# A change to a kernel

A Trainium2 kernel in raw Bass. Each change is traced through the code before it is run; then its result is given, and at the end why.

## The inputs

From the reference program:

~~~python
kernel_name = 'mk_xattn_seq_d1_seqx_r4_74084b'
_drawn_inputs = setup_inputs
def setup_inputs(seed: int=0):
    np.random.seed(seed)
    _w = jnp.asarray
    def _rec_inputs():
        import jax
        import jax.numpy as jnp
        _rk = jax.random.key(seed)
        x = -0.0002928 + 1 * jax.random.normal(jax.random.fold_in(_rk, 1), (2, 512, 256), jnp.float32)
        _lenS = 512 - jax.random.randint(jax.random.fold_in(_rk, 7), (2,), 0, max(1, 512 // 4) + 1, jnp.int32)
        _lenS2 = 1024 - jax.random.randint(jax.random.fold_in(_rk, 8), (2,), 0, max(1, 1024 // 4) + 1, jnp.int32)
        _ctx_1024P = jax.random.normal(jax.random.fold_in(_rk, 11), (2, 16, 256), jnp.float32)
        _ctx_1024c = jax.random.dirichlet(jax.random.fold_in(_rk, 511), 0.3 * jnp.ones((16,), jnp.float32), (2, 1024))
        _ctx_1024t = jnp.einsum('bsk,bkd->bsd', _ctx_1024c, _ctx_1024P)
        _ctx_1024t = _ctx_1024t * jax.lax.rsqrt(jnp.mean(jnp.square(_ctx_1024t)) + 1e-12) * 0.953939
        ctx_1024 = -1.39393e-06 + 0.999914 * (_ctx_1024t + 0.3 * jax.random.normal(jax.random.fold_in(_rk, 611), (2, 1024, 256), jnp.float32))
        return (x, ctx_1024)
    x, ctx_1024 = _rec_inputs()
    def _L0_xattn_setup():
        import jax, jax.numpy as jnp
        import numpy as np
        B, Q, KV = (2, 512, 512)
        D_MODEL = 256
        N_HEADS = 16
        D_KV = 64
        EPS = 1e-06
        key = jax.random.key(seed)
        ks = jax.random.split(key, 7)
        s = 0.02
        return {'hidden_states': jax.random.normal(ks[0], (B, Q, D_MODEL), jnp.float32), 'key_value_states': jax.random.normal(ks[1], (B, KV, D_MODEL), jnp.float32), 'wq': jax.random.normal(ks[2], (D_MODEL, N_HEADS * D_KV), jnp.float32) * s, 'wk': jax.random.normal(ks[3], (D_MODEL, N_HEADS * D_KV), jnp.float32) * s, 'wv': jax.random.normal(ks[4], (D_MODEL, N_HEADS * D_KV), jnp.float32) * s, 'wo': jax.random.normal(ks[5], (N_HEADS * D_KV, D_MODEL), jnp.float32) * s, 'norm_w': jnp.ones((D_MODEL,), jnp.float32)}
    _L0_xattn_all = _L0_xattn_setup()
    _L0_xattn_in = {k: v for k, v in _L0_xattn_all.items() if k in ('wq', 'wk', 'wv', 'wo', 'norm_w')}
    del _L0_xattn_all
    return {'x': x, 'ctx_1024': ctx_1024, 'L0_xattn_wq': _L0_xattn_in['wq'], 'L0_xattn_wk': _L0_xattn_in['wk'], 'L0_xattn_wv': _L0_xattn_in['wv'], 'L0_xattn_wo': _L0_xattn_in['wo'], 'L0_xattn_norm_w': _L0_xattn_in['norm_w']}
def setup_inputs(seed=0):
    import zlib
    import numpy as np
    out = dict(_drawn_inputs(seed))
    spreads = {'L0_xattn_norm_w': (1.0, 0.6)}
    factors = {}
    for name, (base, spread) in spreads.items():
        noise = np.random.default_rng([zlib.crc32(name.encode()), seed]).standard_normal(out[name].shape)
        drawn = base * np.exp(spread * noise) if base else spread * noise
        out[name] = jnp.asarray(drawn.astype(out[name].dtype))
    for name, factor in factors.items():
        out[name] = (out[name] * factor).astype(out[name].dtype)
    return out
~~~

## The kernel

This version passes the check below. Parts that the changes do not touch are left out, as marked.

~~~python
import concourse.bass as bass
from concourse import mybir
from contextlib import ExitStack
def cross_attention_program(nc, x, ctx_in, wq, wk, wv, wo, norm_w, out):
    fp32 = mybir.dt.float32
    f32r = mybir.dt.float32r
    ALU = mybir.AluOpType
    ACT = mybir.ActivationFunctionType
    AX = mybir.AxisListType
    P = 128
    B, Q, D = x.shape
    KV = ctx_in.shape[1]
    INNER = wq.shape[1]
    DK = 64
    EPS = 1e-6
    NT = INNER // P
    NG = B * NT
    DC = D // P
    KT = KV // P
    QT = Q // P
    BANK = 512
# ... lines 22 to 27 stand in the diff
    ctx = ExitStack()
    with ctx:
        def sb(name, shape, dt):
            return ctx.enter_context(nc.sbuf_tensor(name, shape, dt))
        def sem(name):
            return ctx.enter_context(nc.semaphore(name))
        cT = sb("cT", [P, 2, DC, B * KV], f32r)
        xT = sb("xT", [P, 2, DC, B * Q], f32r)
        wT = sb("w_split", [P, 2, 2, DC, P], f32r)
        kst = sb("k_stacks", [P, 2, 2, 2, KV], f32r)
        qst = sb("q_stacks", [P, 2, 2, 2, Q], f32r)
        khl = sb("k_split", [P, 2, KV], f32r)
        qhl = sb("q_split", [P, 2, Q], f32r)
        ctxT = sb("ctxT", [P, B, NT, Q], fp32)
        probs = sb("probs", [P, NP, 2, Q], fp32)
        vals = sb("vals", [P, 2, KT, P], fp32)
        wraw = sb("w_raw", [P, 2, DC, P], fp32)
        acc = sb("acc", [P, 2, Q], fp32)
        accp = sb("acc_pool", [P, 2, Q], fp32)
        rec = sb("rec", [P, Q], fp32)
        xres = sb("xres", [P, NX, D], fp32)
        wo_raw = sb("wo_raw", [P, NT, D], fp32)
        osb = sb("osb", [P, 4, D], fp32)
        mask = sb("mask", [ROWS, ROWS, P], fp32)
        ident = sb("ident", [P, P], fp32)
        ones = sb("ones", [P, DK], fp32)
        nw = sb("nw", [P, DC], fp32)
        ssq = sb("ssq", [P, NX], fp32)
        rstd = sb("rstd", [P, NX], fp32)
        half = sb("minus_half", [P, NX], fp32)
        mpart = sb("mpart", [P, 2 * QT, KH_], fp32)
        mcol = sb("mcol", [P, 2 * QT], fp32)
        v_dram = nc.dram_tensor("v_scratch", [B * KV, INNER], fp32, kind="Internal").ap()
        craw = ctxT[:, 0, :, :].rearrange("p a (b d) -> p (a b) d", d=D)
        xn = ctxT[:, 1, 0:NX * D // Q, :].rearrange("p a (b d) -> p (a b) d", d=D)
        wv_raw = probs[:, 0:2].rearrange("p s j q -> p s (j q)")
        stage = probs[:, 2:4].rearrange("p s j q -> p (s j) q")
        wv_hl = [kst[:, 1, i].rearrange("p j k -> p (j k)").rearrange("p (c n) -> p c n", c=DC)
                 for i in range(2)]
        wo_hl = xT[:].rearrange("p h c t -> p h (c t)").rearrange("p h (n d) -> p h n d", d=D)
        o0 = cT[:].rearrange("p h c t -> p h (c t)").rearrange("p h (n q) -> p h n q", q=Q)
        o1_hi = kst[:, 0].rearrange("p s j k -> p (s j k)").rearrange("p (n q) -> p n q", q=Q)
        o1_lo = [qst[:, 0].rearrange("p s j q -> p (s j) q"),
# ... lines 71 to 75 left out
        ps = ctx.enter_context(nc.psum_tensor("ps", [P, 8, BANK], fp32))
        S = [ps[:, 0:2, :], ps[:, 2:4, :]]
        PV = ps[:, 4, :]
        AUX = [ps[:, 5, :], ps[:, 6, :], ps[:, 7, :]]
        ld_x = sem("ld_x")
        ld_c = [sem(f"ld_c{i}") for i in range(4)]
        ld_nw = sem("ld_nw")
        ld_wv = sem("ld_wv")
# ... lines 84 to 86 left out
        st_v = [sem(f"st_v{i}") for i in range(4)]
        st_o = [sem(f"st_o{i}") for i in range(4)]
        const = sem("const")
        sq_done = sem("sq_done")
        ms_done = sem("ms_done")
        rstd_done = sem("rstd_done")
        xn_done = sem("xn_done")
        tr_ready = sem("tr_ready")
        tr_hi = sem("tr_hi")
        tr_lo = sem("tr_lo")
# ... lines 97 to 99 left out
        w_lo = sem("w_lo")
        v_ready = sem("v_ready")
        v_act = sem("v_act")
        v_dve = sem("v_dve")
        aux_ready = sem("aux_ready")
        aux_free = sem("aux_free")
        hi_done = sem("hi_done")
        st_k0 = sem("st_k0")
        st_k1 = [sem(f"st_k1_{j}") for j in range(2)]
        st_q = [sem(f"st_q{j}") for j in range(2)]
        mcol_ready = sem("mcol_ready")
        s_ready = sem("s_ready")
        p_ready = sem("p_ready")
        pv_done = sem("pv_done")
        ctx_evac = sem("ctx_evac")
        norm_done = sem("norm_done")
        add_dve = sem("add_dve")
        add_pool = sem("add_pool")
        wo_hi = sem("wo_hi")
        wo_lo = sem("wo_lo")
        o_hi = sem("o_hi")
        o_lo = sem("o_lo")
        o_res = sem("o_res")
        zeroed = sem("zeroed")
        rows_k0 = sem("rows_k0")
        rows_k1 = sem("rows_k1")
        rows_q = sem("rows_q")
        PLAN = [
            [], [],
            [("den", 0)], [("k", 0)],
            [("max", 0), ("max", 1)], [("max", 2), ("max", 3)],
            [("max", 4), ("max", 5)], [("max", 6)],
            [("k", 1)], [("max", 7), ("max", 8)],
            [("max", 9), ("max", 10)], [("max", 11), ("max", 12)],
            [("max", 13), ("max", 14)], [("max", 15)],
            [], [("maxT", 0), ("q", 0)],
        ]
        def max_unit(i):
            return i // (QT * KH_), i // QT % KH_, i % QT
        PROJECTIONS = [("k", 0), ("k", 1), ("q", 0)]
        UNITS = [u for units in PLAN for u in units]
        PER = len(UNITS)
        def has(g, what):
            if not isinstance(g, int):
                return True
            return {"den": g >= 1, "k": g < NG - 2, "q": g < NG - 2, "max": g < NG - 1, "maxT": g < NG - 1}[what]
        def order(g):
# ... lines 147 to 153 stand in the diff
        def aux(g, what, i=0):
            if isinstance(g, int):
                n = before(g) + order(g).index((what, i))
                return AUX[n % 3], n
            n = before(2) - 2 * PER + UNITS.index((what, i))
            return AUX[n % 3], PER * g + n
        TAIL = before(NG - 1)
        def tail(i):
            return AUX[(TAIL + i) % 3], TAIL + i
# ... lines 163 to 168 stand in the diff
            with eng.Fori(1, NT - 2) as t:
                body(2 * t, 0, t)
                body(2 * t + 1, 1, t)
            body(NG - 4, 0, NT - 2)
            body(NG - 3, 1, NT - 2)
            body(NG - 2, 0, NT - 1)
            body(NG - 1, 1, NT - 1)
        def more_weights(t):
            return not isinstance(t, int) or t + 2 < NT
        def is_int(g, n):
            return isinstance(g, int) and g == n
        def is_last(g):
            return isinstance(g, int) and g == NG - 1
        def is_first(g):
            return isinstance(g, int) and g == 0
        POOL_ADDS = KT - 2
        STACKED = 2 * 16
        STACKED_K0 = 2 * STACKED
        SPLITS = [(0, n) for n in range(NT)] + [(1, n) for n in range(NT - 1)]
        block = ctx.enter_context(nc.Block())
        def w_columns(w, t):
            return w.rearrange("(c p) (n m) -> p c n m", p=P, m=P)[:, :, t, :]
        @block.sync
        def _(sp):
            def load_w(t):
                sp.dma_start(wraw[:, 0], w_columns(wq, t)).then_inc(ld_w, 16)
# ... lines 195 to 207 stand in the diff
            def stack_keys(r, j, k, done):
                rows, cols = slice(DK * j, DK * j + DK), slice(BANK * k, BANK * k + BANK)
                hi_twice = khl[rows, 0, cols].unsqueeze(1).to_broadcast([DK, 2, BANK])
                copy(kst[0:DK, r, :, j, cols], hi_twice, done)
                copy(kst[DK:P, r, 0, j, cols], khl[rows, 1, cols], done)
# ... lines 213 to 250 stand in the diff
                    sp.wait_ge(w_lo, t + 2)
                    load_w(t + 2)
                if has(g, "k"):
                    sp.wait_ge(s_ready, KT * g + KT // KH_)
                    stack_first_keys(r)
            iterations(sp, body)
            o_rows = out.rearrange("b (n p) d -> p (b n) d", p=P)
            for n in range(NX):
                sp.wait_ge(o_res, n + 1)
                sp.dma_start(o_rows[:, n], osb[:, n % 4]).then_inc(st_o[n % 4], 16)
            for i in range(4):
                sp.wait_ge(st_o[i], 16 * (NX // 4))
        @block.gpsimd
        def _(pool):
            nc.gpsimd.memset(ident[:], 0.0).then_inc(zeroed, 1)
            nc.gpsimd.memset(mask[:], 0.0).then_inc(zeroed, 1)
            pool.wait_ge(zeroed, 2)
            nc.gpsimd.affine_select(out=ident[:], in_=ident[:], compare_op=ALU.not_equal, fill=1.0, base=0,
                                    pattern=[[-1, P]], channel_multiplier=1).then_inc(const, 1)
            nc.gpsimd.affine_select(out=mask[:], in_=mask[:], compare_op=ALU.not_equal, fill=1.0, base=0,
# ... lines 271 to 276 stand in the diff
            pool.wait_ge(const, 4)
            nc.gpsimd.tensor_tensor(rstd[:], rstd[:], half[:], ALU.pow).then_inc(rstd_done, 1)
            pool.wait_ge(v_ready, 2 * NC)
            nc.gpsimd.memset(kst[DK:P, 1, 1].bitcast(fp32), 0.0).then_inc(rows_k1, 1)
            pool.wait_ge(rows_k1, 1)
            nc.gpsimd.memset(kst[DK:DK + ROWS, 1, 1].bitcast(fp32), -1.0).then_inc(rows_k1, 1)
            pool.wait_ge(rows_k1, 2)
            def body(g, r, t):
                pool.wait_ge(p_ready, KT * g + 2)
                if not is_first(g):
                    pool.wait_ge(add_dve, g)
                nc.gpsimd.tensor_tensor(accp[:], probs[:, 0], probs[:, 1], ALU.add).then_inc(add_pool, 1)
                for s in range(2, KT - 1):
                    pool.wait_ge(p_ready, KT * g + s + 1)
                    pool.wait_ge(add_pool, POOL_ADDS * g + s - 1)
                    nc.gpsimd.tensor_tensor(accp[:], accp[:], probs[:, s % NP], ALU.add).then_inc(add_pool, 1)
# ... lines 293 to 302 stand in the diff
            for u in range(2 * NC // 4):
# ... lines 304 to 316 stand in the diff
                nc.scalar.copy(wv_hl[0][:, c], wv_raw[:, c]).then_inc(wv_hi, 1)
            def hi(g, what, i=0):
                bank, u = aux(g, what, i)
                act.wait_ge(aux_ready, u + 1)
                if not (isinstance(g, int) and g == -2):
                    if (what, i) == ("k", 0):
                        act.wait_ge(st_k0, STACKED_K0 * (g + 2))
                    else:
                        for j in range(2):
# ... lines 326 to 346 stand in the diff
                if s >= NP or not first:
                    h = g if s >= NP else g - 1
                    if prev < KT - 1:
                        act.wait_ge(add_pool, POOL_ADDS * h + max(1, prev))
                    else:
                        act.wait_ge(add_dve, h + 1)
                nc.scalar.activation(probs[:, s % NP], S[s % 2], ACT.Exp).then_inc(p_ready, 1)
            def evacuate(g, r, t):
                act.wait_ge(pv_done, KT * g)
                nc.scalar.copy(ctxT[:, 1 - r, t + r - 1, :], PV).then_inc(ctx_evac, 1)
            def body(g, r, t):
                last = is_last(g)
                for s in range(KT):
                    exp(g, s)
                    if s == 0:
                        if not is_first(g):
                            evacuate(g, r, t)
                        if is_int(g, NG - 2):
                            act.wait_ge(ld_wo, 16)
                            nc.scalar.copy(wo_hl[:, 0], wo_raw[:]).then_inc(wo_hi, 1)
                    for what, i in PLAN[2 * s] + PLAN[2 * s + 1]:
                        if what in ("k", "q") and has(g, what):
                            hi(g, what, i)
                    if s == 7 and r == 1 and more_weights(t):
                        split_w_hi(t + 2)
                    if last and s >= 2:
                        for b, n in SPLITS[3 * (s - 2):3 * (s - 1)]:
                            o_hi_split(b, n)
            def o_hi_split(b, n):
                act.wait_ge(norm_done, 2 * n + b + 1)
                nc.scalar.copy(o_split(b, n)[0], ctxT[:, b, n, :]).then_inc(o_hi, 1)
            iterations(act, body)
            evacuate(NG, 0, NT)
# ... lines 380 to 389 stand in the diff
            for u in range(2 * NC // 4):
                grp, c = u // DC, u % DC
                cols = slice(BANK * grp, BANK * grp + BANK)
# ... lines 393 to 411 stand in the diff
                    dve.wait_ge(wv_hi, c + 1)
                    nc.vector.tensor_tensor(wv_hl[1][:, c], wv_raw[:, c], wv_hl[0][:, c].bitcast(fp32),
                                            ALU.subtract).then_inc(wv_lo, 1)
            split_wv_lo()
            def lo(g, what, i=0):
                bank, _ = aux(g, what, i)
                t = khl if what == "k" else qhl
                cols = slice(BANK * i, BANK * i + BANK)
                dve.wait_ge(hi_done, 3 * (g + 2) + PROJECTIONS.index((what, i)) + 1)
                nc.vector.tensor_tensor(t[:, 1, cols], bank, t[:, 0, cols].bitcast(fp32),
                                        ALU.subtract).then_inc(aux_free, 1)
            def reduce(g, i):
                bank, u = aux(g, "max", i)
                dve.wait_ge(aux_ready, u + 1)
                j, k, q = max_unit(i)
                nc.vector.reduce_max(mpart[:, QT * j + q, k:k + 1], bank, AX.X).then_inc(aux_free, 1)
            def combine(g):
                dve.wait_ge(aux_free, aux(g, "max", NMAX - 1)[1] + 1)
                nc.vector.reduce_max(mcol[:], mpart[:], AX.X).then_inc(mcol_ready, 1)
            def spread(g, r):
                bank, u = aux(g, "maxT")
                dve.wait_ge(aux_ready, u + 1)
# ... lines 434 to 457 stand in the diff
                dve.wait_ge(add_pool, POOL_ADDS * (g + 1))
                nc.vector.tensor_tensor(acc[:], accp[:], probs[:, (KT - 1) % NP], ALU.add).then_inc(add_dve, 1)
            def invert(unit):
                bank, u = unit
                dve.wait_ge(aux_ready, u + 1)
                nc.vector.reciprocal(rec[:], bank).then_inc(aux_free, 1)
            def normalise(g, inverted, b, n):
                dve.wait_ge(ctx_evac, g)
                dve.wait_ge(aux_free, inverted)
                nc.vector.tensor_tensor(ctxT[:, b, n, :], ctxT[:, b, n, :], rec[:], ALU.mult).then_inc(norm_done, 1)
            def o_lo_split(b, n):
                dve.wait_ge(o_hi, b * NT + n + 1)
                h, l = o_split(b, n)
                nc.vector.tensor_tensor(l, ctxT[:, b, n, :], h.bitcast(fp32), ALU.subtract).then_inc(o_lo, 1)
            def residual(n, unit):
                bank, u = unit
                dve.wait_ge(aux_ready, u + 1)
                if n >= 4:
                    dve.wait_ge(st_o[n % 4], 16 * (n // 4))
                nc.vector.tensor_tensor(osb[:, n % 4], bank[:, 0:D], xres[:, n], ALU.add).then_inc(o_res, 1)
            def body(g, r, t):
                last = is_last(g)
                if not is_first(g):
                    add(g - 1)
                if r == 0 and not is_first(g) and more_weights(t - 1):
                    split_w_lo(t + 1)
                for s in range(KT):
                    for what, i in PLAN[2 * s] + PLAN[2 * s + 1]:
                        if not has(g, what):
                            continue
                        if what == "max":
                            reduce(g, i)
                            if i == NMAX - 1:
                                combine(g)
                        elif what == "den":
                            unit = tail(DEN_PREV) if last else aux(g, "den")
                            invert(unit)
                        elif what == "maxT":
                            spread(g, 1 - r)
                        else:
                            lo(g, what, i)
                    if s == 2 and not is_first(g):
                        normalise(g, unit[1] + 1, 1 - r, t + r - 1)
                    if s == 3 and is_int(g, NG - 2):
                        dve.wait_ge(wo_hi, 1)
                        nc.vector.tensor_tensor(wo_hl[:, 1], wo_raw[:], wo_hl[:, 0].bitcast(fp32),
                                                ALU.subtract).then_inc(wo_lo, 1)
                    if last and s == 3:
                        for n in range(NT):
                            o_lo_split(0, n)
                        for n in range(NT - 1):
                            o_lo_split(1, n)
            iterations(dve, body)
            add(NG - 1)
            for i in range(WO0, TAIL_UNITS):
                if i == DEN_LAST:
                    invert(tail(i))
                    normalise(NG, DENS_FREE, 1, NT - 1)
                    o_lo_split(1, NT - 1)
                else:
                    residual(i - WO0 - (i > DEN_LAST), tail(i))
        @block.tensor
# ... lines 520 to 539 stand in the diff
            def split_product(bank, lhs, rhs, chunks):
                terms = [(h, l, c) for c in range(chunks) for h, l in ((0, 0), (0, 1), (1, 0))]
                for i, (h, l, c) in enumerate(terms):
                    last = mm(bank, lhs(h, c), rhs(l, c), start=(i == 0), stop=(i == len(terms) - 1))
                return last
            def project(g, what, i, b):
                bank, u = aux(g, what, i)
                aux_wait(u)
                m = 1 if what == "k" else 0
                src, col = (cT, KV * b + BANK * i) if what == "k" else (xT, Q * b)
                split_product(bank, lambda h, c: wT[:, h, m, c], lambda h, c: src[:, h, c, col:col + BANK],
                              DC).then_inc(aux_ready, 1)
            def wait_stacks(g, i):
                j, k, q = max_unit(i)
                if q == 0 and k == 0:
                    pe.wait_ge(st_q[j], STACKED * (g + 2))
                    if j == 0:
                        pe.wait_ge(st_k0, STACKED_K0 * (g + 2))
                elif q == 0:
                    pe.wait_ge(st_k1[j], STACKED * (g + 2))
            def approx_scores(g, r, i):
                bank, u = aux(g, "max", i)
                j, k, q = max_unit(i)
                wait_stacks(g, i)
                aux_wait(u)
                mm(bank, qst[:, r, 0, j, P * q:P * q + P], kst[:, r, 0, j, BANK * k:BANK * k + BANK],
                   start=True, stop=True).then_inc(aux_ready, 1)
            def max_rows(g):
                bank, u = aux(g, "maxT")
                pe.wait_ge(mcol_ready, g + 2)
                aux_wait(u)
                nc.tensor.transpose(bank[0:ROWS, 0:P], mcol[:], ident[:]).then_inc(aux_ready, 1)
            def scores(g, r, s):
                buf = S[s % 2]
                if not (is_first(g) and s < 2):
                    pe.wait_ge(p_ready, KT * g + s - 1)
                keys = slice(P * s, P * s + P)
                for j in range(2):
                    mm(buf[:, j], kst[:, r, 0, j, keys], qst[:, r, 0, j], start=True, stop=False)
                if s == 0:
                    pe.wait_ge(aux_free, aux(g - 1, "maxT")[1] + 1)
                    if is_first(g):
                        pe.wait_ge(rows_k0, 2)
                    if isinstance(g, int) and g == 1:
                        pe.wait_ge(rows_k1, 2)
                for j in range(2):
                    last = mm(buf[:, j], kst[:, r, 1, j, keys], qst[:, r, 1, j], start=False, stop=True)
                last.then_inc(s_ready, 1)
            def values(g, r, s, t):
                pe.wait_ge(p_ready, KT * g + s + 1)
                if s == 0:
                    pe.wait_ge(ld_v[r], 16 * (t + 1))
                    if not is_first(g):
                        pe.wait_ge(ctx_evac, g)
                for j in range(2):
                    rows = slice(DK * j, DK * j + DK)
                    last = mm(PV[rows, :], vals[:, r, s, rows], probs[:, s % NP, j],
                              start=(s == 0), stop=(s == KT - 1))
                last.then_inc(pv_done, 1)
            def denominators(g, unit):
                bank, u = unit
                pe.wait_ge(add_dve, g)
                if isinstance(g, int) and g == NG:
                    tail_wait(DEN_LAST)
                else:
                    aux_wait(u)
                for j in range(2):
                    last = mm(bank[DK * j:DK * j + DK, :], ones[:], acc[:, j], start=True, stop=True)
                last.then_inc(aux_ready, 1)
            def tail_wait(i):
                if i - 3 <= DEN_PREV:
                    pe.wait_ge(aux_free, TAIL + i - 2)
                elif i - 3 == DEN_LAST:
                    pe.wait_ge(aux_free, DENS_FREE)
                else:
                    pe.wait_ge(o_res, i - 3 - WO0 + 1 - (i - 3 > DEN_LAST))
            def output(n, i):
                bank, _ = tail(i)
                tail_wait(i)
                b, rows = n // QT, slice(P * (n % QT), P * (n % QT) + P)
# ... lines 620 to 629 stand in the diff
                rows = slice(P * (v % NC), P * (v % NC) + P)
# ... lines 631 to 642 stand in the diff
                def units(todo):
                    for what, i in todo:
                        if not has(g, what):
                            continue
                        if what == "max":
                            approx_scores(g, 1 - r, i)
                        elif what == "maxT":
                            max_rows(g)
                        elif what == "den":
                            denominators(g, tail(DEN_PREV) if is_last(g) else aux(g, "den"))
                        else:
                            pe.wait_ge(w_lo, t + 2)
                            project(g, what, i, r)
                for s in range(KT):
                    scores(g, r, s)
                    units(PLAN[2 * s])
                    if s > 0:
                        values(g, r, s - 1, t)
                    elif not is_first(g):
                        values(g - 1, 1 - r, KT - 1, t + r - 1)
                    units(PLAN[2 * s + 1])
            iterations(pe, body)
            values(NG - 1, 1, KT - 1, NT - 1)
            pe.wait_ge(wo_lo, 1)
            pe.wait_ge(o_lo, NT)
            for i in range(WO0, TAIL_UNITS):
                if i == DEN_LAST:
                    denominators(NG, tail(i))
                    continue
                n = i - WO0 - (i > DEN_LAST)
                if n == QT:
                    pe.wait_ge(o_lo, 2 * NT)
                output(n, i)
_INS = ['x', 'ctx_1024', 'L0_xattn_wq', 'L0_xattn_wk', 'L0_xattn_wv', 'L0_xattn_wo', 'L0_xattn_norm_w']
def kernel(**inputs):
    import numpy as _np
    import concourse.bacc as _bacc
    from concourse import mybir as _mybir
    from concourse.bass_utils import run_bass_kernel_spmd as _run
    nc = _bacc.Bacc("TRN2", target_bir_lowering=False, num_devices=1)
    arrays, args = {}, []
# ... lines 684 to 691 left out
~~~

## The check

Each version is built for the chip and then run in the instruction-level simulator with its race detector on. The run must end, and the outputs must be finite and agree with the reference within bounds. A version can fail by a data race, a semaphore race, a deadlock, NaN or inf, wrong values, a read of memory that it has not written, or a refusal by the build. The simulator fills memory that was never written with NaN and refuses most reads of bytes that still belong to an earlier tile.

## Change 1, to the kernel above

~~~diff
--- before.py
+++ after.py
@@ -22,6 +22,8 @@
     KH_ = KV // BANK
     NX = B * Q // P
     NC = B * KV // P
+    XU = NX * DC // 4
+    CU = NC * DC // 4
     NP = 4
     ROWS = 2 * QT
     NMAX = 2 * QT * KH_
@@ -147,7 +149,7 @@
             if g == -2:
                 return PROJECTIONS
             if g == -1:
-                return [("max", i) for i in range(NMAX)] + [("maxT", 0)] + PROJECTIONS
+                return [("max", i) for i in range(NMAX)] + [("k", 0), ("k", 1), ("maxT", 0), ("q", 0)]
             return [u for u in UNITS if has(g, u[0])]
         def before(g):
             return sum(len(order(h)) for h in range(-2, g))
@@ -163,6 +165,14 @@
         DEN_PREV, WO0, DEN_LAST = 0, 1, 3
         TAIL_UNITS = 1 + NX + 1
         DENS_FREE = TAIL + 2
+        AFTER_V = [[] for _ in range(2 * NC)]
+        AFTER_V[3] = [("norm", 0)]
+        for i in range(XU):
+            AFTER_V[4 + i] = [("xT", i)]
+        AFTER_V[8] = [("q", -2)]
+        for i in range(NMAX):
+            AFTER_V[13 + i] = [("max", i)]
+        AFTER_V[29] = [("k", -1)]
         def iterations(eng, body):
             body(0, 0, 0)
             body(1, 1, 0)
@@ -195,13 +205,13 @@
                 sp.dma_start(wraw[:, 1], w_columns(wk, t)).then_inc(ld_w, 16)
             x_rows = x.rearrange("b (n p) d -> p (b n) d", p=P)
             c_rows = ctx_in.rearrange("b (n p) d -> p (b n) d", p=P)
-            sp.dma_start(xres[:], x_rows).then_inc(ld_x, 16)
             for i in range(4):
                 sp.dma_start(craw[:, 4 * i:4 * i + 4], c_rows[:, 4 * i:4 * i + 4]).then_inc(ld_c[i], 16)
+            load_w(0)
+            sp.dma_start(wv_raw, wv.rearrange("(c p) n -> p c n", p=P)).then_inc(ld_wv, 16)
+            sp.dma_start(xres[:], x_rows).then_inc(ld_x, 16)
             with nc.allow_non_contiguous_dma(reason="256 scales, one per partition and chunk"):
                 sp.dma_start(nw[:], norm_w.rearrange("(c p) -> p c", p=P)).then_inc(ld_nw, 16)
-            load_w(0)
-            sp.dma_start(wv_raw, wv.rearrange("(c p) n -> p c n", p=P)).then_inc(ld_wv, 16)
             sp.dma_start(wo_raw[:], wo.rearrange("(n p) d -> p n d", p=P)).then_inc(ld_wo, 16)
             def copy(dst, src, done):
                 sp.dma_start(dst.bitcast(fp32), src.bitcast(fp32)).then_inc(done, 16)
@@ -213,38 +223,53 @@
             def stack_first_keys(r):
                 for j in range(2):
                     stack_keys(r, j, 0, st_k0)
+            def stack_queries(r, j):
+                rows = slice(DK * j, DK * j + DK)
+                copy(qst[DK:P, r, 0, j], qhl[rows, 0], st_q[j])
+                copy(qst[0:DK, r, :, j], qhl[rows], st_q[j])
             def stack_rest(r):
                 for j in range(2):
-                    rows = slice(DK * j, DK * j + DK)
-                    copy(qst[DK:P, r, 0, j], qhl[rows, 0], st_q[j])
-                    copy(qst[0:DK, r, :, j], qhl[rows], st_q[j])
+                    stack_queries(r, j)
                     stack_keys(r, j, 1, st_k1[j])
             def load_v(g, r, t):
                 src = v_dram.rearrange("(b k p) (n m) -> p b k n m", p=P, k=KT, m=P)[:, r, :, t, :]
                 sp.dma_start(vals[:, r], src).then_inc(ld_v[r], 16)
-            sp.wait_ge(aux_free, aux(-2, "q")[1] + 1)
-            stack_first_keys(0)
-            stack_rest(0)
-            sp.wait_ge(w_lo, 1)
-            load_w(1)
             v_rows = v_dram.rearrange("(n p) (h c) -> p n h c", p=P, c=BANK)
             for v in range(2 * NC):
                 sp.wait_ge(v_act if v % 2 == 0 else v_dve, v // 2 + 1)
                 sp.dma_start(v_rows[:, v % NC, v // NC], stage[:, v % 4]).then_inc(st_v[v % 4], 16)
-            for i in range(4):
-                sp.wait_ge(st_v[i], 16 * (2 * NC // 4))
-            load_v(0, 0, 0)
+                if v == 3:
+                    sp.wait_ge(aux_free, aux(-2, "k", 1)[1] + 1)
+                    stack_first_keys(0)
+                if v == 5:
+                    for j in range(2):
+                        stack_keys(0, j, 1, st_k1[j])
+                if v == 7:
+                    sp.wait_ge(w_lo, 1)
+                    load_w(1)
+                if v == 9:
+                    sp.wait_ge(aux_free, aux(-2, "q")[1] + 1)
+                    for j in range(2):
+                        stack_queries(0, j)
+                if v == NC + 4:
+                    for i in range(4):
+                        sp.wait_ge(st_v[i], 16 * (NC // 4))
+                    load_v(0, 0, 0)
             def body(g, r, t):
                 if is_last(g):
                     return
-                sp.wait_ge(aux_free, aux(g - 1, "q")[1] + 1)
                 if is_first(g):
                     sp.wait_ge(v_ready, 2 * NC)
+                    sp.wait_ge(aux_free, aux(-1, "k", 1)[1] + 1)
                     stack_first_keys(1)
-                else:
+                sp.wait_ge(aux_free, aux(g - 1, "q")[1] + 1)
+                if not is_first(g):
                     sp.wait_ge(s_ready, KT * (g - 1) + KT if r == 0 else KT * g)
                 stack_rest(1 - r)
-                if not is_first(g):
+                if is_first(g):
+                    for i in range(4):
+                        sp.wait_ge(st_v[i], 16 * (2 * NC // 4))
+                else:
                     sp.wait_ge(pv_done, KT * g)
                 load_v(g + 1, 1 - r, t + r)
                 if r == 0 and more_weights(t):
@@ -271,6 +296,13 @@
                                     pattern=[[-1, ROWS], [0, P]], channel_multiplier=1).then_inc(const, 1)
             nc.gpsimd.memset(ones[:], 1.0).then_inc(const, 1)
             nc.gpsimd.memset(half[:], -0.5).then_inc(const, 1)
+            pool.wait_ge(const, 4)
+            nc.gpsimd.memset(kst[DK:P, 0, 1].bitcast(fp32), 0.0).then_inc(rows_k0, 1)
+            pool.wait_ge(rows_k0, 1)
+            nc.gpsimd.memset(kst[DK:DK + ROWS, 0, 1].bitcast(fp32), -1.0).then_inc(rows_k0, 1)
+            pool.wait_ge(rows_k0, 2)
+            nc.gpsimd.memset(qst[DK:P, :, 1].bitcast(fp32), 0.0).then_inc(rows_q, 1)
+            pool.wait_ge(rows_q, 1)
             pool.wait_ge(sq_done, NX)
             nc.gpsimd.tensor_scalar(rstd[:], ssq[:], 1.0 / D, EPS, ALU.mult, ALU.add).then_inc(ms_done, 1)
             pool.wait_ge(ms_done, 1)
@@ -293,10 +325,6 @@
             iterations(pool, body)
         @block.scalar
         def _(act):
-            act.wait_ge(ld_x, 16)
-            for n in range(NX):
-                nc.scalar.activation(xn[:, n], xres[:, n], ACT.Square,
-                                     accum_out=ssq[:, n:n + 1]).then_inc(sq_done, 1)
             def split_w_hi(t):
                 act.wait_ge(ld_w, 32 * (t + 1))
                 nc.scalar.copy(wT[:, 0], wraw[:]).then_inc(w_hi, 1)
@@ -304,13 +332,6 @@
                 grp, c = u // DC, u % DC
                 act.wait_ge(tr_ready, u + 1)
                 nc.scalar.copy(cT[:, 0, c, BANK * grp:BANK * grp + BANK], ps[:, u % 4, :]).then_inc(tr_hi, 1)
-            act.wait_ge(ld_nw, 16)
-            for u in range(2 * NX // 4):
-                grp, c = u // DC, u % DC
-                n = u + 2 * NC // 4
-                act.wait_ge(tr_ready, n + 1)
-                nc.scalar.activation(xT[:, 0, c, BANK * grp:BANK * grp + BANK], ps[:, n % 4, :], ACT.Copy,
-                                     scale=nw[:, c:c + 1]).then_inc(tr_hi, 1)
             split_w_hi(0)
             act.wait_ge(ld_wv, 16)
             for c in range(DC):
@@ -326,21 +347,41 @@
                             act.wait_ge((st_k1 if what == "k" else st_q)[j], STACKED * (g + 2))
                 dst = khl[:, 0, BANK * i:BANK * i + BANK] if what == "k" else qhl[:, 0, :]
                 nc.scalar.copy(dst, bank).then_inc(hi_done, 1)
-            for what, i in PROJECTIONS:
-                hi(-2, what, i)
-            for v in range(0, 2 * NC, 2):
-                act.wait_ge(v_ready, v + 1)
-                if v >= 4:
-                    act.wait_ge(st_v[v % 4], 16 * (v // 4))
-                nc.scalar.copy(stage[:, v % 4], ps[:, v % 4, :]).then_inc(v_act, 1)
-            for what, i in PROJECTIONS:
-                hi(-1, what, i)
+            for i in range(KH_):
+                hi(-2, "k", i)
+            act.wait_ge(ld_x, 16)
+            for n in range(NX):
+                nc.scalar.activation(xn[:, n], xres[:, n], ACT.Square,
+                                     accum_out=ssq[:, n:n + 1]).then_inc(sq_done, 1)
+            def xT_hi(u):
+                grp, c = u // DC, u % DC
+                act.wait_ge(tr_ready, CU + u + 1)
+                nc.scalar.activation(xT[:, 0, c, BANK * grp:BANK * grp + BANK], PV, ACT.Copy,
+                                     scale=nw[:, c:c + 1]).then_inc(tr_hi, 1)
+            for v in range(2 * NC):
+                if v % 2 == 0:
+                    act.wait_ge(v_ready, v + 1)
+                    if v >= 4:
+                        act.wait_ge(st_v[v % 4], 16 * (v // 4))
+                    nc.scalar.copy(stage[:, v % 4], ps[:, v % 4, :]).then_inc(v_act, 1)
+                for what, i in AFTER_V[v]:
+                    if what == "xT":
+                        if i == 0:
+                            act.wait_ge(ld_nw, 16)
+                        xT_hi(i)
+                    elif what == "q":
+                        hi(i, "q")
+                    elif what == "k":
+                        for h in range(KH_):
+                            hi(i, "k", h)
+            hi(-1, "q")
             split_w_hi(1)
-            for i in range(4):
-                act.wait_ge(st_v[i], 16 * (2 * NC // 4))
             def exp(g, s):
                 act.wait_ge(s_ready, KT * g + s + 1)
                 first = is_first(g)
+                if first and s == 2:
+                    for i in range(4):
+                        act.wait_ge(st_v[i], 16 * (2 * NC // 4))
                 if s >= 4 or not first:
                     act.wait_ge(pv_done, KT * g + s - 3)
                 prev = s - NP if s >= NP else s - NP + KT
@@ -380,10 +421,6 @@
             o_hi_split(1, NT - 1)
         @block.vector
         def _(dve):
-            nc.vector.memset(kst[DK:P, 0, 1].bitcast(fp32), 0.0).then_inc(rows_k0, 1)
-            dve.wait_ge(rows_k0, 1)
-            nc.vector.memset(kst[DK:DK + ROWS, 0, 1].bitcast(fp32), -1.0).then_inc(rows_k0, 1)
-            nc.vector.memset(qst[DK:P, :, 1].bitcast(fp32), 0.0).then_inc(rows_q, 1)
             def split_w_lo(t):
                 dve.wait_ge(w_hi, t + 1)
                 nc.vector.tensor_tensor(wT[:, 1], wraw[:], wT[:, 0].bitcast(fp32), ALU.subtract).then_inc(w_lo, 1)
@@ -393,19 +430,6 @@
                 dve.wait_ge(tr_hi, u + 1)
                 nc.vector.tensor_tensor(cT[:, 1, c, cols], ps[:, u % 4, :], cT[:, 0, c, cols].bitcast(fp32),
                                         ALU.subtract).then_inc(tr_lo, 1)
-                if u == 3:
-                    dve.wait_ge(rstd_done, 1)
-                    for n in range(NX):
-                        nc.vector.tensor_scalar(xn[:, n], xres[:, n], rstd[:, n:n + 1], None,
-                                                ALU.mult).then_inc(xn_done, 1)
-            for u in range(2 * NX // 4):
-                grp, c = u // DC, u % DC
-                n = u + 2 * NC // 4
-                cols = slice(BANK * grp, BANK * grp + BANK)
-                dve.wait_ge(tr_hi, n + 1)
-                nc.vector.scalar_tensor_tensor(out=xT[:, 1, c, cols], in0=ps[:, n % 4, :], scalar=nw[:, c:c + 1],
-                                               in1=xT[:, 0, c, cols].bitcast(fp32), op0=ALU.mult,
-                                               op1=ALU.subtract).then_inc(tr_lo, 1)
             split_w_lo(0)
             def split_wv_lo():
                 for c in range(DC):
@@ -434,24 +458,42 @@
                 dst = qst[DK:DK + ROWS, r, 1].rearrange("p j (n q) -> p (j n) q", q=P)
                 src = bank[0:ROWS, 0:P].unsqueeze(1).to_broadcast([ROWS, ROWS, P])
                 nc.vector.tensor_tensor(dst, src, mask[:], ALU.mult).then_inc(aux_free, 1)
-            for what, i in PROJECTIONS:
-                lo(-2, what, i)
-            i = 0
+            for i in range(KH_):
+                lo(-2, "k", i)
+            def xT_lo(u):
+                grp, c = u // DC, u % DC
+                cols = slice(BANK * grp, BANK * grp + BANK)
+                dve.wait_ge(tr_hi, CU + u + 1)
+                nc.vector.scalar_tensor_tensor(out=xT[:, 1, c, cols], in0=PV, scalar=nw[:, c:c + 1],
+                                               in1=xT[:, 0, c, cols].bitcast(fp32), op0=ALU.mult,
+                                               op1=ALU.subtract).then_inc(tr_lo, 1)
             for v in range(2 * NC):
-                if v >= NC and i < NMAX:
-                    reduce(-1, i)
-                    i += 1
                 if v % 2 == 1:
                     dve.wait_ge(v_ready, v + 1)
                     if v >= 4:
                         dve.wait_ge(st_v[v % 4], 16 * (v // 4))
                     nc.vector.tensor_copy(stage[:, v % 4], ps[:, v % 4, :]).then_inc(v_dve, 1)
-            combine(-1)
+                for what, i in AFTER_V[v]:
+                    if what == "norm":
+                        dve.wait_ge(rstd_done, 1)
+                        for n in range(NX):
+                            nc.vector.tensor_scalar(xn[:, n], xres[:, n], rstd[:, n:n + 1], None,
+                                                    ALU.mult).then_inc(xn_done, 1)
+                    elif what == "xT":
+                        xT_lo(i)
+                    elif what == "q":
+                        lo(i, "q")
+                    elif what == "max":
+                        reduce(-1, i)
+                        if i == NMAX - 1:
+                            combine(-1)
+                    else:
+                        for h in range(KH_):
+                            lo(i, "k", h)
             dve.wait_ge(const, 4)
             dve.wait_ge(rows_q, 1)
             spread(-1, 0)
-            for what, i in PROJECTIONS:
-                lo(-1, what, i)
+            lo(-1, "q")
             split_w_lo(1)
             def add(g):
                 dve.wait_ge(p_ready, KT * (g + 1))
@@ -520,20 +562,17 @@
         def _(pe):
             mm = nc.tensor.matmul
             pe.wait_ge(const, 1)
-            for u in range(2 * (NC + NX) // 4):
-                if u < 2 * NC // 4:
-                    src, grp, c = craw, u // DC, u % DC
-                    pe.wait_ge(ld_c[grp], 16)
-                else:
-                    src, grp, c = xn, (u - 2 * NC // 4) // DC, u % DC
-                    pe.wait_ge(xn_done, NX)
+            def transposes(src, bank, u):
+                for i in range(4):
+                    last = nc.tensor.transpose(bank[:, P * i:P * i + P],
+                                               src[:, 4 * (u // DC) + i, P * (u % DC):P * (u % DC) + P], ident[:])
+                last.then_inc(tr_ready, 1)
+            for u in range(CU):
+                pe.wait_ge(ld_c[u // DC], 16)
                 if u >= 4:
                     pe.wait_ge(tr_lo, u - 3)
-                for i in range(4):
-                    last = nc.tensor.transpose(ps[:, u % 4, P * i:P * i + P],
-                                               src[:, 4 * grp + i, P * c:P * c + P], ident[:])
-                last.then_inc(tr_ready, 1)
-            pe.wait_ge(tr_lo, 2 * (NC + NX) // 4)
+                transposes(craw, ps[:, u % 4, :], u)
+            pe.wait_ge(tr_lo, CU)
             def aux_wait(u):
                 if not (isinstance(u, int) and u < 3):
                     pe.wait_ge(aux_free, u - 2)
@@ -620,10 +659,9 @@
                 split_product(bank[:, 0:D], lambda h, c: o_split(b, c)[h][:, rows], lambda l, c: wo_hl[:, l, c],
                               NT).then_inc(aux_ready, 1)
             pe.wait_ge(w_lo, 1)
-            for what, i in PROJECTIONS:
-                project(-2, what, i, 0)
+            for i in range(KH_):
+                project(-2, "k", i, 0)
             pe.wait_ge(wv_lo, DC)
-            i = 0
             for v in range(2 * NC):
                 if v >= 4:
                     pe.wait_ge(v_act if v % 2 == 0 else v_dve, (v - 4) // 2 + 1)
@@ -631,12 +669,21 @@
                 cols = slice(BANK * (v // NC), BANK * (v // NC) + BANK)
                 split_product(ps[:, v % 4, :], lambda h, c: cT[:, h, c, rows], lambda l, c: wv_hl[l][:, c, cols],
                               DC).then_inc(v_ready, 1)
-                if v >= NC and i < NMAX:
-                    approx_scores(-1, 0, i)
-                    i += 1
+                for what, i in AFTER_V[v]:
+                    if what == "xT":
+                        pe.wait_ge(xn_done, NX)
+                        pe.wait_ge(tr_lo, CU + i)
+                        transposes(xn, PV, i)
+                    elif what == "q":
+                        pe.wait_ge(tr_lo, CU + XU)
+                        project(i, "q", 0, 0)
+                    elif what == "max":
+                        approx_scores(-1, 0, i)
+                    elif what == "k":
+                        for h in range(KH_):
+                            project(i, "k", h, 1)
             max_rows(-1)
-            for what, i in PROJECTIONS:
-                project(-1, what, i, 1)
+            project(-1, "q", 0, 1)
             pe.wait_ge(v_act, NC)
             pe.wait_ge(v_dve, NC)
             def body(g, r, t):
~~~

### Trace

1. Hunks in diff order.
 - Constants XU and CU.
 - `order(-1)` now puts ("k",0),("k",1) before maxT.
 - The `AFTER_V` schedule is new.
 - SP initial loads are reordered.
 - SP gains `stack_queries`. The first stacks, `load_w(1)` and `load_v(0,0,0)` move inside the V store loop. Waits in body(0) are rearranged.
 - Pool takes the zero and -1 rows of kst slot 0 and the zero rows of qst (rows_k0, rows_q).
 - ACT: Square moves after hi(-2,k). xT high parts now read PV (bank 4). Projections are interleaved. The st_v wait moves into exp(0,2).
 - DVE: the memsets go. norm, xT_lo, q, max and k are interleaved.
 - PE: transposes are factored out, x is transposed into PV, and projections are interleaved.

2. Constants. DC=2, NX=8, NC=16, KH_=2, QT=4, NT=8, NG=16, KT=8, NMAX=16, so XU=4 and CU=8. AFTER_V has 32 entries: 3 norm, 4..7 xT, 8 q(-2), 13..28 max 0..15, 29 k(-1). No entry overwrites another, and 28 < 32.

3. Do aux unit numbers match issue order on each engine?
 - Units: g=-2 gives 0,1,2. g=-1 gives max 3..18, k0 19, k1 20, maxT 21, q 22. `before(0)` stays 23, so the loop's and the tail's arithmetic is unchanged.
 - PE issues k0, k1, then q at v=8, max at 13..28, k,k at 29, max_rows, q. That matches aux_ready.
 - DVE, the only incrementer of aux_free, does lo k0, k1, q, sixteen reduces, lo k, k, spread, lo q. That matches too.
 - PE reuse: max 0 is u=3 and waits aux_free>=1. k0 is u=19 and waits 17, which frees unit 16, the previous holder of that bank.

4. hi_done: ACT order is k0,k1,q,k0,k1,q = 1..6. lo waits `3 * (g + 2) + PROJECTIONS.index((what, i)) + 1`, giving 1,2,3 then 4,5,6. The argument form `hi(i, "q")` with i=-2 makes g=-2 and skips the stack waits, as intended. `project(i, "k", h, 1)` has g=-1, b=1.

5. xT through PV.
 - For i=0 PE waits xn_done 8 and tr_lo 8, transposes into bank 4, and tr_ready becomes 9. ACT waits `CU + u + 1` = 9 and writes xT high; tr_hi is 9. DVE waits 9, reads PV, and tr_lo is 9.
 - For i=1 PE waits tr_lo 9. The last is i=3, ending at 12, and q waits `CU + XU` = 12.
 - ACT and DVE reads of bank 4 are ordered by tr_hi, so no bank collision arises. nw reaches DVE through ACT's ld_nw wait and tr_hi. The next user of PV is values(0,..), far later on PE, after tr_lo 12.

6. Can norm deadlock? DVE at v=3 waits rstd_done. Pool needs sq_done 8. ACT does the Squares after hi(-2,k), which needs only unit 0 and 1 products and w_lo 1, earlier on PE and DVE. ld_x is issued unconditionally. PE has meanwhile issued v=4 needing v_act 1. ACT copies v=0 right after the Squares. No cycle. Square's scratch output in xn is overwritten by DVE only after sq_done, then rstd_done.

7. SP loop.
 - v=3 waits aux_free>=2, met before the V loop on DVE. Stacks of columns 0..511 use st_k0 = 4*16 = 64.
 - v=5 stacks columns 512..1023, already covered by aux_free 2; st_k1[j] is 32.
 - v=7: w_lo 1 means both readers of wraw are done, so load_w(1) is safe.
 - v=9: DVE's copy 9 follows lo(-2,q), and the aux_free>=3 wait is met. st_q[j] is 32.
 - PE's max 0 at v=13 needs st_q[0]=32 and st_k0=64. i=4 needs st_k1[0], i=8 st_q[1], i=12 st_k1[1], all already issued. PE v=13 needs v_dve 5, that is copy 9. No cycle.

8. Early load_v at v=20. It waits st_v[i]>=64, but stores 16..20 have already been issued, so can their increments fill the count? Store 16 follows v_act 9, and that ACT copy waited `st_v[0]` >= 64. Stores 17, 18 and 19 follow the same wait on their semaphores. Hence each value of 64 was reached by four complete stores before the fifth was issued. The Trainium skill's DMA page warns about two DMAs in flight sharing a semaphore; here the stage reuse wait keeps them apart.
 Bytes: v=0..15 write all 2048 rows, columns 0..511. load_v(0,0,0) reads rows 0..1023, columns 0..127. Stores 16..31 touch columns 512..1023. These are disjoint, though interleaved by row. A detector that used bounding ranges would object; exact footprints are clear.

9. body(0) on SP waits v_ready 32 and aux_free 21 (k1 is u=20), then stacks into kst slot 1, the former wv_hl, whose last PE reader is v=31. Next aux_free 23 for q, then stack_rest(1). st_v at 128 precedes load_v(1,1,0), whose rows 1024..2047 were written by v=8..15. hi(-1,k,0) waits st_k0 64, before the second stacking can raise it. hi(-1,q) waits st_q 32 likewise.

10. Pool memsets. kst[DK:P,0,1] is disjoint from stack writes (kst[0:DK,...] and kst[DK:P,r,0]). The zeroing and the -1 are separated by `pool.wait_ge(rows_k0, 1)`. qst[DK:P,:,1] is disjoint from qst[0:DK] and qst[DK:P,r,0]. spread on DVE waits rows_q 1, and PE waits rows_k0 2 at g=0. These are SBUF operands starting at partition 64, legal for Pool, of the same form as its kst slot 1 memset. Pool still reaches its own rstd work before the v_ready wait.

11. probs reuse. exp(0,0) and exp(0,1) write slots 0 and 1, formerly wv_raw. DVE's wv_lo reads precede PE's `pe.wait_ge(wv_lo, DC)` and so s_ready. Slots 2 and 3 are stage; exp(0,2) first waits all st_v at 128, and exp(0,3) follows it. The S banks 0..3 are protected by v_act 16 and v_dve 16, with 16 copies on each engine.

12. PE's V banks. v=0..3 reuse transpose banks 0..3 after tr_lo 8. From v=4 the wait is (v-4)//2+1, unchanged. wT: ACT's split_w_hi(1) comes after hi(-1,q), which waited aux_ready 23, the last projection using slice 0. DVE's split_w_lo(1) waits w_hi 2. combine(-1) waits aux_free 19 after its own sixteenth reduce, and max_rows waits mcol_ready 1.

13. Weighing. Unit numbering, semaphore counts and aliases all agree. The riskiest new access is load_v(0,0,0) running beside stores 21..31. It is closed by `sp.wait_ge(st_v[i], 16 * (NC // 4))` together with the column split at 512. The remaining doubt is how finely the detector resolves interleaved DRAM ranges. The forecast is a pass.

Verdict before the run: it passes the check (chance of passing: 88 in 100).

### Result

The version passed the check.

## Why change 1 passed

A near version failed with a data race:

~~~text
RaceCondition: Serialization hazard (Pool instruction with Q7 core 4 writing SBUF partitions 64-79 then Pool instruction with Q7 core 0 writing SBUF partitions 64-79): the earlier instruction is Pool instruction #11 and engine Pool is only synchronized with Pool instructions through #6 when the current instruction issues; two Q7 cores both reading, or both writing, the same 16 SBUF partitions at the same time can corrupt data and hang the Pool engine (seen on trn2 hardware). Make the Pool engine wait for the earlier instruction's completion before it issues the current one.
Earlier instruction:
[cut]
~~~

From that version to this one:

~~~diff
--- before.py
+++ after.py
@@ -297,8 +297,11 @@
             nc.gpsimd.memset(ones[:], 1.0).then_inc(const, 1)
             nc.gpsimd.memset(half[:], -0.5).then_inc(const, 1)
+            pool.wait_ge(const, 4)
             nc.gpsimd.memset(kst[DK:P, 0, 1].bitcast(fp32), 0.0).then_inc(rows_k0, 1)
             pool.wait_ge(rows_k0, 1)
             nc.gpsimd.memset(kst[DK:DK + ROWS, 0, 1].bitcast(fp32), -1.0).then_inc(rows_k0, 1)
+            pool.wait_ge(rows_k0, 2)
             nc.gpsimd.memset(qst[DK:P, :, 1].bitcast(fp32), 0.0).then_inc(rows_q, 1)
+            pool.wait_ge(rows_q, 1)
             pool.wait_ge(sq_done, NX)
             nc.gpsimd.tensor_scalar(rstd[:], ssq[:], 1.0 / D, EPS, ALU.mult, ALU.add).then_inc(ms_done, 1)
~~~

The easiest break was the Pool preamble. The change puts memsets starting at partition 64 between Pool instructions starting at partition 0.

The deciding rule comes from the message: two Q7 cores must not both read, or both write, the same 16 partitions at once. Cores are counted from the operand's start partition, so partitions 64-79 belong to core 4 in `ones[:]` or `half[:]` and to core 0 in `kst[DK:P, 0, 1]`. The GPSIMD page adds that consecutive Pool instructions are no barrier between cores.

`pool.wait_ge(const, 4)` completes the start-0 writes first. The near version lacks it. Its message, core 4 writing and then core 0, fits that boundary: likely the `half[:]` memset followed by the first `kst` memset.

`pool.wait_ge(rows_q, 1)` guards the way back, from `qst[DK:P, :, 1]` at start 64 to `rstd[:]` at start 0; `sq_done` does not cover it. Its removal alone is not run. `pool.wait_ge(rows_k0, 2)` separates two start-64 writes on one core map, so this rule does not need it.

Before the change DVE did these memsets. The later `kst[DK:P, 1, 1]` memset is held from the `rstd` pow by the chain `rstd_done`, `xn_done`, PE, `v_ready`.

On a chip. No chip run of this version is shown, and a pass in the simulator leaves that open.

The trace in hindsight. The forecast was right, but no step closed the decisive risk. Step 10 covers these memsets: it checks disjointness, quotes only `pool.wait_ge(rows_k0, 1)`, and calls the operands legal. It never asks which Q7 core serves partitions 64-79, nor uses `const` 4 or `rows_q` 1 on Pool.

Step 13 is false in "running beside stores 21..31". `sp.wait_ge(st_v[i], 16 * (NC // 4))` asks only 64 each, so stores 17..20 may be in flight as well; store 16 has landed, because the ACT copy behind store 20 waited `st_v[0]` >= 80. The range is 17..31. Step 8's column split covers them all.

The pass settles, for the simulator only, the doubt over interleaved DRAM ranges in steps 8 and 13. The counts in steps 2 to 9, 11 and 12 recompute as written.

To carry over. When memsets with a nonzero start partition move onto Pool, compare each Pool neighbour's start partition.
